# A change to a kernel

A Trainium2 kernel in raw Bass for eight cores. Each change is traced through the code before it is run; then its result is given, and at the end why.

## The inputs

From the reference program:

~~~python
kernel_name = 'mk_early_fusion_d1_tok_img4096_r4_9874d1'
~~~

The reference program's inputs, by name, type and shape, before any split over the cores:

~~~text
x: float32 [16, 128, 64, 2]
txt: float32 [16, 128, 1024]
L0_tok_log_dt: float32 [128]
L0_tok_B: float32 [128, 64, 2]
L0_tok_inv_A_real: float32 [128, 64]
L0_tok_A_imag: float32 [128, 64]
L0_attn_Win: float32 [128, 1024]
L0_attn_bin: float32 [128]
L0_attn_ln1_w: float32 [4, 128]
L0_attn_ln1_b: float32 [4, 128]
L0_attn_phz_re: float32 [4, 128]
L0_attn_phz_im: float32 [4, 128]
L0_attn_lc_re: float32 [4, 128]
L0_attn_lc_im: float32 [4, 128]
L0_attn_sc_lin: float32 [4, 128]
L0_attn_ln2_w: float32 [4, 128]
L0_attn_ln2_b: float32 [4, 128]
L0_attn_W1: float32 [4, 512, 128]
L0_attn_b1: float32 [4, 512]
L0_attn_W2: float32 [4, 128, 512]
L0_attn_b2: float32 [4, 128]
L0_attn_lnl_w: float32 [128]
L0_attn_lnl_b: float32 [128]
L0_attn_Wout: float32 [1024, 128]
L0_attn_bout: float32 [1024]
L0_ffn_gate_w: float32 [8, 1024]
L0_ffn_base_w: float32 [1024, 1024]
L0_ffn_base_b: float32 [1024]
L0_ffn_lora_A: float32 [8, 16, 1024]
L0_ffn_lora_B: float32 [8, 1024, 16]
~~~

## The kernel

This version passes the check below. Parts that the changes do not touch are left out, as marked.

~~~python
from contextlib import ExitStack
import numpy as np
import concourse.bass as bass
from concourse import mybir
F32 = mybir.dt.float32
F32R = mybir.dt.float32r
U32 = mybir.dt.uint32
ALU = mybir.AluOpType
ACT = mybir.ActivationFunctionType
AX = mybir.AxisListType
P = 128
CORES = 8
ALL_BATCH = 16
BATCH = ALL_BATCH // CORES
SEQ = 256
TOK = 128
VOC = 1024
KC = VOC // P
STATES = 64
DIM = 128
DFF = 512
FC = DFF // P
DEPTH = 4
EXPERTS = 8
RANK = 16
EPS = 1e-5
TILES = 2 * BATCH
# ... lines 28 to 38 left out
CA = BATCH * KC
POWERS = [P * a + NB * par for par in range(P // NB) for a in range(KC)]
# ... lines 41 to 48 left out
PI_IN = float(np.nextafter(np.float32(np.pi), np.float32(0)))
LN1_W, LN1_B, PHZ_RE, PHZ_IM, LC_RE, LC_IM, SC_LIN, LN2_W, LN2_B, B2, LNL_W, LNL_B = range(12)
N_VEC = 12
ER = EXPERTS * RANK
# ... lines 53 to 61 stand in the diff
WF_PIECE = N_WF // (LOADS * SPLITS)
assert WF_PIECE * LOADS * SPLITS == N_WF and WF_PIECE % 2 == 0
TILE_OF = [2 * b + 1 for b in range(BATCH)] + [2 * b for b in range(BATCH)]
assert BATCH == 2
# ... lines 66 to 71 left out
EARLY, EARLY_LAYERS = 8, 1
def double(eng, step, rot, products, layers, m, end):
    n_layers = layers.stop - layers.start
    while m < end:
        k = min(m, SEQ - 1 - m)
        here = lambda part: rot[:, part, layers, 1:1 + k]
        turn = lambda part: rot[:, part, layers, m:m + 1].to_broadcast([P, n_layers, k])
        part_of = lambda n: products[:, n, 0:n_layers * k].rearrange("p (l k) -> p l k", l=n_layers)
        step(*(eng.tensor_tensor(part_of(n), here(a), turn(b), ALU.mult)
               for n, (a, b) in enumerate(((0, 0), (1, 1), (0, 1), (1, 0)))))
        step(eng.tensor_tensor(rot[:, 0, layers, m + 1:m + 1 + k], part_of(0), part_of(1), ALU.subtract),
             eng.tensor_tensor(rot[:, 1, layers, m + 1:m + 1 + k], part_of(2), part_of(3), ALU.add))
        m *= 2
def double_one(eng, step, rot, products, l, m, end):
    while m < end:
        k = min(m, SEQ - 1 - m)
        here = lambda part: rot[:, part, l, 1:1 + k]
        turn = lambda part: rot[:, part, l, m:m + 1]
        step(*(eng.tensor_scalar(products[:, n, 0:k], here(1), turn(1 - n), None, ALU.mult) for n in range(2)))
        step(*(eng.scalar_tensor_tensor(rot[:, n, l, m + 1:m + 1 + k], here(0), turn(n), products[:, n, 0:k], ALU.mult, op)
               for n, op in enumerate((ALU.subtract, ALU.add))))
        m *= 2
def made(n, ring=RING):
    return n + (1 + ring)
def half(h):
    return slice(h * HALF, (h + 1) * HALF)
def half_made(n, h, ring=RING):
    return made(HALVES * n + h, HALVES * ring)
def free(n):
    return n + 1
def both_free(n):
    return HALVES * free(n)
def build(nc, log_dt, tok_a, tok_c, txt, win_n, bin_, vecs, b1, w1_t, w2_n, experts, row_bias, out):
    with ExitStack() as whole:
        def sb(ctx, name, shape, dt=F32):
            return ctx.enter_context(nc.sbuf_tensor(name, shape, dt))
        def psum(ctx, name, shape, dt=F32):
            return ctx.enter_context(nc.psum_tensor(name, shape, dt))
        def sem(ctx, name):
            return ctx.enter_context(nc.semaphore(name))
        hc = sb(whole, "hc", [P, BATCH, SEQ // P, DIM])
        row = sb(whole, "row", [P, TILES, VOC])
        ident = sb(whole, "ident", [P, P])
        center = sb(whole, "center", [P, P])
        center_sc = sb(whole, "center_sc", [P, DEPTH, P])
        minus_half = sb(whole, "minus_half", [P, 4])
        vec = sb(whole, "vec", [P, DEPTH, N_VEC])
        b1_sb = sb(whole, "b1_sb", [P, DEPTH, FC])
        w1 = sb(whole, "w1", [P, DEPTH, DFF])
        bin_row = sb(whole, "bin_row", [P, DIM])
        rot = sb(whole, "rot", [P, 2, DEPTH, SEQ])
        rotation_products = sb(whole, "rotation_products", [P, 4, P])
        rate = sb(whole, "rate", [P, DEPTH])
        kT = sb(whole, "kT", [P, CA, TOK])
        winc = sb(whole, "winc", [P, KC, DIM])
# ... lines 127 to 132 left out
        with ExitStack() as late:
            wf = sb(late, "wf", [P, 2, N_WF], F32R)
            layers_and_experts(nc, sb, psum, sem, experts, row_bias, row, hc, ident, center, center_sc, minus_half, vec, b1_sb,
                               w1, w2_raw, bin_row, rot, rotation_products, rate, state0, kT, winc, mv, wf, out)
def tokens_and_projection(nc, sb, psum, sem, log_dt, tok_a, tok_c, txt, win_n, bin_, vecs, b1, w1_t, w2_n,
                          hc, row, ident, center, center_sc, minus_half, vec, b1_sb, w1, w2_raw, bin_row, rot, rotation_products,
                          rate, state0, kT, winc, mv):
    with ExitStack() as ctx:
# ... lines 141 to 143 left out
        both = sb(ctx, "both", [P, 2, TOK, BATCH])
# ... lines 145 to 148 left out
        half = sb(ctx, "half", [P, DEPTH])
# ... lines 150 to 205 left out
        y2_made = sem(ctx, "y2_made")
# ... lines 207 to 242 left out
        def _(sp):
            sp.dma_start(ldt[:], log_dt.to_broadcast([P, TOK])).then_inc(par_in, 16)
            for part in (RE, IM):
                sp.dma_start(par[part], tok_a).then_inc(par_in, 16)
            sp.dma_start(vec[:], vecs).then_inc(vec_in, 16)
            for k in range(2):
                for part in (RE, IM):
                    sp.dma_start(c_in_sb[part, k], tok_c[k]).then_inc(c_in, 16)
            sp.dma_start(win[:], win_n).then_inc(win_in, 16)
            sp.dma_start(bin_sb[:], bin_).then_inc(win_in, 16)
            for b in range(BATCH):
                sp.dma_start(row[:, 2 * b + 1], txt[b]).then_inc(text_in[b], 16)
            sp.dma_start(b1_sb[:], b1).then_inc(ffn_in, 16)
            sp.dma_start(w1[:], w1_t).then_inc(ffn_in, 16)
            sp.dma_start(w2_raw[:], w2_n).then_inc(ffn_in, 16)
            sp.wait_ge(ffn_in, 48)
        @block.gpsimd
        def _(pool):
            count = [0]
            def step(*several):
                for ins in several:
                    count[0] += 1
                    ins.then_inc(pool_small, 1)
# ... lines 266 to 305 left out
            def expand_y(n):
# ... lines 307 to 310 left out
                pool.tensor_tensor(
                    y[:, n % RING_BLOCKS, 1], w_im[:, hs, NA:].unsqueeze(3).to_broadcast([P, H_BLOCK, NB1, NB0]),
                    n2[:, hs].unsqueeze(2).to_broadcast([P, H_BLOCK, NB1, NB0]), ALU.mult).then_inc(y2_made, 1)
# ... lines 314 to 326 left out
            pool.memset(half[:], 0.5).then_inc(consts, 1)
# ... lines 328 to 362 left out
        def _(dve):
            count = [0]
            def issue(ins):
                count[0] += 1
                ins.then_inc(dve_small, 1)
# ... lines 368 to 379 left out
            X, THETA, K, R, RHO, DT, EAR, T, OMT, EM1, E, S2, ER_, EI, PAR2, AR2, A2, Q, AR, TA = range(20)
# ... lines 381 to 411 left out
            dve.tensor_scalar(whole_turns, turns[:], ROUND, None, ALU.add).then_inc(rounded, 1)
# ... lines 413 to 417 left out
            dve.tensor_scalar(center[:], ident[:], -1.0 / DIM, None, ALU.add).then_inc(center_made, 1)
# ... lines 419 to 463 left out
            def expand(n):
# ... lines 465 to 480 left out
                dve.tensor_tensor(x[:, r], x_ps, x[:, r], ALU.add).then_inc(xs_made, 1)
# ... lines 482 to 492 left out
            def row_eps(at):
                dve.wait_ge(mv_made, at.stop)
                dve.tensor_scalar(var_eps[:, at], mv[:, at, 1], EPS, None, ALU.add).then_inc(ve_made, 1)
            def scale_items(i, of):
                dve.wait_ge(rstd_made, max(1, i - BATCH + 2))
                dve.scalar_tensor_tensor(place(hc, i), of, rstd[:, i:i + 1], bin_row[:], ALU.mult, ALU.add).then_inc(items_made, 1)
# ... lines 499 to 522 left out
        def _(act):
            X, THETA, K, R, RHO, DT, EAR, T, OMT, EM1, E, S2, ER_, EI = range(14)
# ... lines 525 to 530 left out
            act.activation(small[:, T], small[:, X], ACT.Tanh, scale=0.5).then_inc(act_small, 1)
# ... lines 532 to 534 left out
            def round_turns(q):
                act.wait_ge(turns_steps, q * TURN_STEPS + 1)
                act.wait_ge(dve_tables, TABLES * q)
                act.activation(whole_turns, turns[:], ACT.Copy, bias=ROUND).then_inc(rounded, 1)
            def sines(q):
# ... lines 540 to 544 left out
                def cosine(dst, part, at):
                    act.activation(dst, size_of_turn[part, :, at], ACT.Sin, scale=-TURN, bias=half_pi[part]).then_inc(trig_made, 1)
# ... lines 547 to 571 left out
            act.activation(winc[:].rearrange("p c d -> p (c d)"), win[:], ACT.Copy, scale=-1.0 / VOC, accum_out=win_mean[:]).then_inc(win_counted, 1)
            act.wait_ge(win_counted, 1)
            act.activation(win[:], win[:], ACT.Identity, bias=win_mean[:]).then_inc(win_centered, 1)
# ... lines 575 to 610 left out
        def _(pe):
            def expand(n):
# ... lines 613 to 616 left out
                pe.wait_ge(y2_made, n + 1)
# ... lines 618 to 632 left out
            def project(i):
# ... lines 634 to 639 left out
                for c in range(KC):
                    rows = xT[:, i, c] if i < BATCH else kT[:, (i - BATCH) * KC + c]
                    mm = pe.matmul(proj_bank[i], rows, winc[:, c], start=(c == 0), stop=(c == KC - 1))
                mm.then_inc(proj_done, 1)
            def center_weights():
                pe.wait_ge(center_made, 1)
                pe.wait_ge(win_centered, 1)
                for k, bank in enumerate(winc_bank):
                    for c in range(4):
                        at = slice((4 * k + c) * P, (4 * k + c + 1) * P)
                        mm = pe.matmul(bank[:, c], win[:, at], center[:], start=True, stop=True)
                    mm.then_inc(winc_done, 1)
# ... lines 652 to 654 left out
            def turn_text(k):
# ... lines 656 to 659 left out
                for c in range(4):
                    mm = pe.transpose(text_bank[k][:, c], row[:, 2 * b + 1, (4 * part + c) * P:(4 * part + c + 1) * P], ident[:])
# ... lines 662 to 665 left out
            center_weights()
# ... lines 667 to 675 left out
            for k in range(2):
                for c in range(4):
                    mm = pe.transpose(rows_bank[k][:, c], kT[:, 4 * k + c], ident[:])
                mm.then_inc(rows_turned, 1)
            project(BATCH)
def layers_and_experts(nc, sb, psum, sem, experts, row_bias, row, hc, ident, center, center_sc, minus_half, vec, b1_sb,
                       w1, w2_raw, bin_row, rot, rotation_products, rate, state0, kT, winc, mv, wf, out):
    with ExitStack() as ctx:
        def buf(name, shape, dt=F32):
# ... lines 685 to 693 stand in the diff
        xn = [buf(f"xn{n}", [P, CH, P]) for n in (1, 2)]
        w2c = buf("w2c", [P, DEPTH, FC, DIM])
# ... lines 696 to 701 stand in the diff
        y2 = buf("y2l", [P, SEQ])
        s = buf("s", [P, FC, SEQ])
        wf_raw = buf("wf_raw", [P, LOAD_RING - 1, SPLITS, WF_PIECE])
        bias = kT[:].rearrange("p a h -> p (a h)").rearrange("p (k v) -> p k v", k=2)
        late_stats = buf("late_stats", [P, HALVES, 6])
# ... lines 707 to 710 left out
        ag = buf("ag", [P, AG])
        z_hi = buf("z_hi", [P, RING, P], F32R)
        z_lo = buf("z_lo", [P, RING, P], F32R)
        r_stats = buf("r_stats", [P, HALVES, 6])
# ... lines 715 to 720 left out
        x_hi = buf("x_hi", [P, RING, VOC], F32R)
        x_lo = buf("x_lo", [P, RING, VOC], F32R)
# ... lines 723 to 734 left out
        banks = psum(ctx, "banks", [P, 8, 512])
        pair = lambda b: banks[:, b:b + 2].rearrange("p b v -> p (b v)")
        c_ps = [banks[:, b, 0:SEQ].rearrange("p (c d) -> p c d", c=CH) for b in (0, 3)]
        turned_y = banks[:, 1].rearrange("p (k l) -> p k l", k=2)
        gain = banks[:, 2].rearrange("p (k l) -> p k l", k=2)
        y = banks[:, 4, 0:SEQ]
        m_ps = [banks[:, 5 + j % 3, 0:SEQ] for j in range(FC)]
        low_ps = banks[:, 3, 0:P]
        level_ps = banks[:, 2, 0:1]
        ag_ps = banks[:, 0, 0:2 * AG].rearrange("p (k n) -> p k n", k=2)
        y_ps = pair(1)
        x_ps = pair(4)
        r_ps = pair(6)
        late_proj_ps = banks[:, 5, 0:P]
        late_rows_ps = [banks[:, b] for b in (6, 7)]
# ... lines 750 to 756 stand in the diff
        late_rows_turned = sem(ctx, "late_rows_turned")
        late_rows_moved = sem(ctx, "late_rows_moved")
        late_counted = sem(ctx, "late_counted")
        late_aggregated = sem(ctx, "late_aggregated")
        late_ve_made = sem(ctx, "late_ve_made")
        late_rstd_made = sem(ctx, "late_rstd_made")
        late_projected = sem(ctx, "late_projected")
        late_items_made = sem(ctx, "late_items_made")
        weights_done = sem(ctx, "weights_done")
        weights_made = sem(ctx, "weights_made")
# ... lines 767 to 776 left out
        y2_made = sem(ctx, "y2l_made")
        m_done = sem(ctx, "m_done")
        s_made = sem(ctx, "s_made")
        load_in = [sem(ctx, f"load_in{r}") for r in range(LOAD_RING)]
        rot_steps = sem(ctx, "rot_steps")
        rot_dve_steps = sem(ctx, "rot_dve_steps")
        late_rotations = sem(ctx, "late_rotations")
        eps_made = sem(ctx, "eps_made")
        hi_made = sem(ctx, "hi_made")
        lo_made = sem(ctx, "lo_made")
        lo_dve_made = sem(ctx, "lo_dve_made")
        z_made = sem(ctx, "experts_z_made")
# ... lines 789 to 794 stand in the diff
        r_counted = sem(ctx, "experts_r_counted")
        r_aggregated = sem(ctx, "experts_r_aggregated")
        r_ve_made = sem(ctx, "experts_r_ve_made")
        r_rstd_made = sem(ctx, "experts_r_rstd_made")
        bias_counted = sem(ctx, "bias_counted")
        wout_counted = sem(ctx, "wout_counted")
# ... lines 801 to 819 left out
        result_made = sem(ctx, "experts_result_made")
        x_constants = sem(ctx, "experts_constants")
        x_waited = sem(ctx, "experts_waited")
# ... lines 823 to 829 stand in the diff
            return i % 2 == 0
        shared = w2_raw[:].rearrange("p l f -> p (l f)")[:, 0:SPLITS * WF_PIECE].rearrange("p (k w) -> p k w", k=SPLITS)
        def place_of(load):
            r = load % LOAD_RING
            return wf_raw[:, r] if r < LOAD_RING - 1 else shared
        def piece(n):
# ... lines 836 to 841 stand in the diff
        def carry(eng):
            eng.sem_inc(x_waited, 1)
        @block.sync
        def _(sp):
# ... lines 846 to 863 stand in the diff
            for t in range(TILES):
                for h in range(HALVES):
                    sp.wait_ge(result_made, half_made(t, h))
                    sp.dma_start(out[t // 2, (t % 2) * P:(t % 2 + 1) * P, half(h)], row[:, t, half(h)]).then_inc(stored, 16)
            sp.wait_ge(stored, 16 * TILES * HALVES)
        @block.gpsimd
        def _(pool):
# ... lines 871 to 877 left out
            def split_low(n):
                raw, at = piece(n)
                pool.wait_ge(hi_made, n + 1)
                pool.tensor_tensor(wf[:, 1, at], raw, wf[:, 0, at].bitcast(F32), ALU.subtract).then_inc(lo_made, 1)
# ... lines 882 to 887 stand in the diff
                pool.wait_ge(r_ve_made, t + 1)
                pool.tensor_tensor(r_rstd[:, t:t + 1], r_ve[:], minus_half[:, 0:1], ALU.pow).then_inc(r_rstd_made, 1)
            def row_bias(t):
                if t == 0:
                    pool.wait_ge(bias_in[1], 16)
                pool.wait_ge(row_level_made, t + 1)
                pool.tensor_tensor(row[:, t], row[:, t], bias[:, 1], ALU.add).then_inc(h2_b_made, 1)
            def slot(t, p, after):
                if t == 0:
                    biased_row(TILES - 1)
# ... lines 898 to 900 left out
            pool.memset(eps_part[:], (EPS / DIM) ** 0.5).then_inc(eps_made, 1)
            count = [0]
            def step(*several):
                for ins in several:
# ... lines 905 to 913 stand in the diff
                    row_rstd(0, one)
                if two is not None:
                    row_rstd(1, two)
                if not first_leads(i):
                    row_rstd(0, one)
                for n, (layers, have, want) in enumerate(late.get(i, [])):
                    double(pool, step, rot, rotation_products, layers, have, want)
# ... lines 921 to 937 stand in the diff
            biased_row(2)
            row_bias(0)
            slots(pool, slot)
        @block.vector
        def _(dve):
            count = [0]
            def step(*several):
                for ins in several:
                    count[0] += 1
                    ins.then_inc(rot_dve_steps, 1)
                dve.wait_ge(rot_dve_steps, count[0])
# ... lines 949 to 953 left out
            def split_low(n):
                raw, at = piece(n)
                dve.wait_ge(hi_made, n + 1)
                dve.tensor_tensor(wf[:, 1, at], raw, wf[:, 0, at].bitcast(F32), ALU.subtract).then_inc(lo_dve_made, 1)
# ... lines 958 to 961 left out
            def copy_second(u):
                dve.wait_ge(var_made[1], u + 1)
                dve.wait_ge(centered[1], u + 1)
                if u == 0:
                    dve.wait_ge(weights_made, 1)
                dve.tensor_tensor(hc[:, u % BATCH], c_ps[u % BATCH], b2_row[:, u // BATCH].unsqueeze(1).to_broadcast([P, CH, P]),
                                  ALU.add).then_inc(copied[1], 1)
            def late_row_stats():
                for h in range(HALVES):
                    dve.wait_ge(late_rows_turned, h + 1)
                    dve.bn_stats(late_stats[:, h], late_rows_ps[h]).then_inc(late_counted, 1)
            def late_row_moments():
                dve.wait_ge(late_counted, HALVES)
                dve.bn_aggr(late_mv, late_stats[:].rearrange("p a b -> p (a b)")).then_inc(late_aggregated, 1)
                dve.wait_ge(late_aggregated, 1)
                dve.tensor_scalar(late_ve[:], late_mv[:, 1:2], EPS, None, ALU.add).then_inc(late_ve_made, 1)
            def late_tokens():
                dve.wait_ge(late_projected, 1)
                dve.wait_ge(late_rstd_made, 1)
                dve.scalar_tensor_tensor(place(hc, LATE_TOKENS), late_proj_ps, late_rstd[:], bin_row[:], ALU.mult, ALU.add
                                         ).then_inc(late_items_made, 1)
            def gate_pick(t):
# ... lines 984 to 988 left out
                dve.tensor_tensor(ag[:], ag_ps[:, 0], ag[:], ALU.add).then_inc(ag_added, 1)
                dve.wait_ge(ag_added, made(t, 1))
                carry(dve)
                dve.max(top[:], ag[:, ER:AG]).then_inc(gate_steps, 1)
# ... lines 993 to 995 left out
                dve.max_index(top_at[:], top[:], ag[:, ER:AG]).then_inc(gate_steps, 1)
# ... lines 997 to 1001 left out
            def gate_weigh(t):
                g = t * GATE_STEPS
                dve.wait_ge(ratio_made, t + 1)
                dve.tensor_scalar(share[:, 0:1], ratio[:], -1.0, 1.0, ALU.mult, ALU.add).then_inc(gate_steps, 1)
                dve.tensor_scalar(share[:, 1:2], ratio[:], 1.0, None, ALU.add).then_inc(gate_steps, 1)
                dve.wait_ge(gate_steps, g + 7)
                dve.tensor_scalar(weight[:], picked[:, 0], share[:, 0:1], None, ALU.mult).then_inc(gate_steps, 1)
            def low_rank(t):
                g = t * GATE_STEPS
                dve.wait_ge(gate_steps, g + 9)
                dve.scalar_tensor_tensor(weight[:], picked[:, 1], share[:, 1:2], weight[:], ALU.mult, ALU.add).then_inc(weight_made, 1)
# ... lines 1013 to 1016 left out
            def finish(t, p):
                dve.wait_ge(h2_b_made, made(t))
                for h in range(HALVES):
                    dve.wait_ge(r_done, half_made(t, h, 1))
                    dve.scalar_tensor_tensor(row[:, t, half(h)], r_ps[:, half(h)], r_rstd[:, t:t + 1], row[:, t, half(h)],
                                             ALU.mult, ALU.add).then_inc(result_made, 1)
# ... lines 1023 to 1028 left out
            def wout_level():
                dve.wait_ge(wout_counted, 2)
                dve.tensor_tensor(wout_mean, sums[:, 1:2], sums[:, 2:3], ALU.add).then_inc(wout_mean_made, 1)
            def row_level(t):
                dve.wait_ge(level_done, t + 1)
                if t == 0:
                    dve.wait_ge(bias_counted, 1)
# ... lines 1036 to 1041 stand in the diff
                    dve.wait_ge(y_done, half_made(t, h, 1))
                    dve.scalar_tensor_tensor(row[:, t, half(h)], y_ps[:, half(h)], level[:, t:t + 1], row[:, t, half(h)],
                                             ALU.subtract, ALU.add).then_inc(h2_made, 1)
            def row_stats(t):
                for h in range(HALVES):
                    dve.wait_ge(h2_made, half_made(t, h, 1))
                    dve.bn_stats(r_stats[:, h], row[:, t, half(h)]).then_inc(r_counted, 1)
                dve.wait_ge(r_counted, HALVES * (t + 1))
# ... lines 1050 to 1053 left out
                dve.tensor_scalar(r_ve[:], r_mv[:, 1:2], EPS, None, ALU.add).then_inc(r_ve_made, 1)
            def row_low(t, p, hs=range(HALVES)):
                for h in hs:
                    dve.wait_ge(x_hi_made, half_made(t, h))
                    dve.tensor_tensor(x_lo[:, p, half(h)], x_ps[:, half(h)], x_hi[:, p, half(h)].bitcast(F32), ALU.subtract
# ... lines 1059 to 1062 left out
            def slot(t, p, after):
                gate_pick(t)
                gate_weigh(t)
                low_rank(t)
# ... lines 1067 to 1078 left out
            for l in range(EARLY_LAYERS):
                double_one(dve, step, rot, rotated, l, SEQ // 4, SEQ)
            for i in range(UNITS):
                one, two = halves(i)
                if first_leads(i):
                    if one >= BATCH:
                        copy_first(one)
                    normalize(0, one)
                if two is not None:
                    copy_second(two)
                    normalize(1, two)
                if not first_leads(i):
                    if one >= BATCH:
                        copy_first(one)
# ... lines 1093 to 1106 stand in the diff
                for part in range(2):
                    dve.wait_ge(turned_y_made, one + 1)
                    dve.tensor_tensor_scan(gain[:, part], rate[:, l:l + 1].to_broadcast([P, SEQ]), turned_y[:, part],
                                           state0[:, part, l:l + 1], ALU.mult, ALU.add).then_inc(gain_made, 1)
                if i == 0:
                    late_tokens()
                if one > 0:
                    dve.wait_ge(centered[1], one)
# ... lines 1115 to 1122 stand in the diff
            dve.sem_inc(x_lo_made, HALVES * RING)
            dve.sem_inc(result_made, HALVES * RING)
            dve.wait_ge(x_constants, 1)
            normalize(0, UNITS)
            copy_second(UNITS - 1)
            normalize(1, UNITS - 1)
# ... lines 1129 to 1138 left out
            normalize(0, UNITS + 1)
# ... lines 1140 to 1142 left out
        def _(act):
            def variance(k, u):
# ... lines 1145 to 1147 left out
                for c in range(CH):
                    ins = act.activation(squares[k][:, c], c_ps[u % BATCH][:, c], ACT.Square, scale=DIM ** -0.5,
                                         bias=eps_part[:], accum_out=var[k][:, c:c + 1])
                ins.then_inc(var_made[k], 1)
            def split_high(n):
                load, k = divmod(n, SPLITS)
                raw, at = piece(n)
                if k == 0:
                    act.wait_ge(load_in[load % LOAD_RING], 16 * (load // LOAD_RING + 1))
                act.activation(wf[:, 0, at], raw, ACT.Copy).then_inc(hi_made, 1)
            def move_weights(k):
                act.wait_ge(weights_done, k + 1)
                dst = b2_row[:] if k == 0 else w2c[:, k - 1]
                act.activation(dst, weights_ps[k], ACT.Copy).then_inc(weights_made, 1)
            def scaled_second(u):
                l = u // BATCH
                act.wait_ge(turned[1], u + 1)
                if u > 0:
                    act.wait_ge(m_done, FC * u)
                act.activation(y2[:], t_ps(1, u), ACT.Identity, bias=vec[:, l, LN2_B:LN2_B + 1],
                               scale=vec[:, l, LN2_W:LN2_W + 1]).then_inc(y2_made, 1)
            def hidden_silu(u):
                l = u // BATCH
                for j in range(FC):
                    act.wait_ge(m_done, FC * u + j + 1)
                    if u > 0:
                        act.wait_ge(centered[0], BATCH + u)
                    act.activation(s[:, j], m_ps[j], ACT.Silu, bias=b1_sb[:, l, j:j + 1]).then_inc(s_made, 1)
            def ahead_z(t):
                u = UNITS + t // 2
                act.wait_ge(turned[0], u + 1)
                act.wait_ge(centered[1], UNITS)
                if t >= RING:
                    act.wait_ge(z_lo_made, t - RING + 1)
                act.activation(z[:, t % RING], t_ps(0, u)[:, (t % 2) * P:(t % 2 + 1) * P], ACT.Identity, bias=vec[:, 0, LNL_B:LNL_B + 1],
# ... lines 1183 to 1188 left out
            def ahead_x(t, p):
                act.wait_ge(ag_base_done, free(t))
                for h in range(HALVES):
                    act.wait_ge(x_turned, half_made(t, h, 1))
# ... lines 1193 to 1207 stand in the diff
                act.wait_ge(x_turned, both_free(t + 1))
                act.wait_ge(r_counted, HALVES * (t + 1))
                act.activation(row[:, t], row[:, t], ACT.Identity, bias=level[:, t:t + 1]).then_inc(row_level_made, 1)
# ... lines 1211 to 1227 left out
            for i in range(UNITS):
                one, two = halves(i)
                if first_leads(i):
                    variance(0, one)
                if two is not None:
                    variance(1, two)
                if not first_leads(i):
                    variance(0, one)
                if i == 0:
                    for h in range(HALVES):
                        act.wait_ge(late_counted, h + 1)
# ... lines 1239 to 1248 stand in the diff
                act.wait_ge(turned[0], one + 1)
                if one > 0:
                    act.wait_ge(turned_y_made, one)
                act.activation(y, t_ps(0, one), ACT.Silu, bias=vec[:, l, LN1_B:LN1_B + 1],
                               scale=vec[:, l, LN1_W:LN1_W + 1]).then_inc(y_made, 1)
                if two is not None and first_leads(i):
                    scaled_second(two)
                if i == 0:
                    for k in range(3):
# ... lines 1258 to 1269 stand in the diff
            ahead_z(0)
            ahead_z_hi(0)
            scaled_second(UNITS - 1)
# ... lines 1273 to 1279 stand in the diff
            slots(act, slot)
        @block.tensor
        def _(pe):
            def keep_clock(n, bank):
                for _ in range(n):
                    pe.matmul(banks[:, bank, SEQ:SEQ + P], ident[:], ident[:], start=True, stop=True)
# ... lines 1286 to 1289 left out
            def state_before_mix(u):
                pe.wait_ge(xn_made[0], u + 1)
                if u >= BATCH:
                    pe.wait_ge(copied[0], u - BATCH + 1)
                add_state(u % BATCH, False)
            def center_mix(u):
                for part, conv in enumerate((conv_re, conv_im)):
                    pe.wait_ge(conv_made, 2 * u + part + 1)
                    for c in range(CH):
                        mm = pe.matmul(c_ps[u % BATCH][:, c], conv[:, c * P:(c + 1) * P], center_sc[:, u // BATCH], start=False,
                                       stop=(part == 1 and c == CH - 1))
# ... lines 1301 to 1306 stand in the diff
                mm.then_inc(turned[k], 1)
            def center_weights(k):
                if k < 2:
                    pe.wait_ge(late_rows_moved, k + 1)
                else:
                    pe.wait_ge(weights_made, k - 1)
                for c in range(FC):
# ... lines 1314 to 1325 stand in the diff
            def state_before_back(u):
                pe.wait_ge(xn_made[1], u + 1)
                pe.wait_ge(copied[1], u + 1)
                add_state(u % BATCH, False)
            def back(u, js=range(FC)):
                l = u // BATCH
                for j in js:
                    pe.wait_ge(s_made, FC * u + j + 1)
                    for c in range(CH):
                        mm = pe.matmul(c_ps[u % BATCH][:, c], s[:, j, c * P:(c + 1) * P], w2c[:, l, j], start=False,
                                       stop=(j == FC - 1 and c == CH - 1))
                if js[-1] == FC - 1:
                    mm.then_inc(centered[0], 1)
            late_kT = kT[:, KC:2 * KC]
            def late_turn():
                per = KC // HALVES
                for h in range(HALVES):
# ... lines 1343 to 1345 left out
            def late_project():
                for c in range(KC):
                    mm = pe.matmul(late_proj_ps, late_kT[:, c], winc[:, c], start=(c == 0), stop=(c == KC - 1))
                mm.then_inc(late_projected, 1)
            def wide(dst, x_hi_c, x_lo_c, at, start, stop, hs=range(HALVES), x_lo_at=None):
                for k, (x, lo) in enumerate(((x_hi_c, False), (x_hi_c, True), (x_lo_c, False))):
                    if k == 2 and x_lo_at is not None:
                        pe.wait_ge(x_lo_made, x_lo_at)
                    for h in hs:
                        w = wf[:, int(lo), at + h * HALF:at + (h + 1) * HALF]
                        mm = pe.matmul(dst[:, half(h)], x, w, start=(start and k == 0), stop=(stop and k == 2))
# ... lines 1357 to 1364 stand in the diff
                pe.matmul(level_ps, z[:, t % RING], wout_mean, start=True, stop=True).then_inc(level_done, 1)
                pe.wait_ge(z_lo_made, t + 1)
                for h in range(HALVES):
                    if h == HALVES - 1:
                        pe.wait_ge(level_made, t + 1)
                    wide(y_ps, z_hi[:, t % RING], z_lo[:, t % RING], WF_OUT, True, True, [h]).then_inc(y_done, 1)
            def turn_rows(t, hs=range(HALVES)):
                pe.wait_ge(x_lo_made, HALVES * (t + RING))
                for h in hs:
                    pe.wait_ge(h2_made, half_made(t, h, 1))
                    for c in range(h * KC // HALVES, (h + 1) * KC // HALVES):
                        mm = pe.transpose(x_ps[:, c * P:(c + 1) * P], row[:, t, c * P:(c + 1) * P], ident[:])
                    mm.then_inc(x_turned, 1)
            def low_and_gate(t, p):
                pe.wait_ge(ag_added, free(t))
                for c in range(KC):
                    if c % (KC // HALVES) == 0:
                        pe.wait_ge(x_lo_made, half_made(t, c // (KC // HALVES)))
                    cs = slice(c * P, (c + 1) * P)
                    w = wf[:, :, WF_AG + c * AG:WF_AG + (c + 1) * AG]
                    if c == 0:
                        pe.matmul(ag_ps, x_hi[:, p, cs], w, start=True, stop=False)
                    pe.matmul(ag_ps[:, 0], x_lo[:, p, cs], w[:, 0], start=False, stop=False)
                    if c > 0:
# ... lines 1389 to 1394 stand in the diff
                for c in chunks:
                    cs = slice(c * P, (c + 1) * P)
                    mm = wide(r_ps, x_hi[:, p, cs], x_lo[:, p, cs], WF_BASE + c * VOC, c == 0, False, hs,
                              half_made(t, 0) if c == 0 else None)
                    if c == KC - 1 and hs[-1] == HALVES - 1:
# ... lines 1400 to 1406 left out
            def low_output(t, h):
                pe.wait_ge(low_lo_made, made(t, 1))
                wide(r_ps, low_hi[:], low_lo[:], WF_B, False, True, [h]).then_inc(r_done, 1)
            def slot(t, p, after):
# ... lines 1411 to 1413 left out
                if t == 0:
                    low_and_gate(t, p)
                    turn_normal(0, UNITS + 1)
# ... lines 1417 to 1425 left out
                for h in range(HALVES):
                    base(t, p, [7], [h])
                    low_output(t, h)
            for i in range(UNITS):
                one, two = halves(i)
                if i == 0:
# ... lines 1432 to 1457 stand in the diff
                    pe.wait_ge(late_items_made, 1)
                    first_of(1)
                center_mix(one)
                if two is not None and first_leads(i):
                    back(two)
            for n in (ag_done, low_turned):
                pe.sem_inc(n, 1)
            for n in (y_done, x_turned, r_done):
                pe.sem_inc(n, HALVES)
            pe.sem_inc(ag_base_done, RING)
            keep_clock(6, 4)
            turn_normal(0, UNITS)
            turn_normal(1, UNITS - 1)
            state_before_back(UNITS - 1)
            output(0)
            hidden(UNITS - 1)
            turn_rows(0, [0])
            back(UNITS - 1)
# ... lines 1476 to 1478 left out
def kernel(x, txt, L0_tok_log_dt, L0_tok_B, L0_tok_inv_A_real, L0_tok_A_imag, L0_attn_Win, L0_attn_bin,
           L0_attn_ln1_w, L0_attn_ln1_b, L0_attn_phz_re, L0_attn_phz_im, L0_attn_lc_re, L0_attn_lc_im,
           L0_attn_sc_lin, L0_attn_ln2_w, L0_attn_ln2_b, L0_attn_W1, L0_attn_b1, L0_attn_W2, L0_attn_b2,
           L0_attn_lnl_w, L0_attn_lnl_b, L0_attn_Wout, L0_attn_bout, L0_ffn_gate_w, L0_ffn_base_w,
# ... lines 1483 to 1485 left out
    arr = np.asarray
    per_layer = [L0_attn_ln1_w, L0_attn_ln1_b, L0_attn_phz_re, L0_attn_phz_im, L0_attn_lc_re, L0_attn_lc_im,
                 L0_attn_sc_lin, L0_attn_ln2_w, L0_attn_ln2_b, L0_attn_b2]
    once = [np.broadcast_to(arr(v), (DEPTH, DIM)) for v in (L0_attn_lnl_w, L0_attn_lnl_b)]
    def chunked(w):
        w = arr(w)
        return w.reshape(-1, P, w.shape[-1]).transpose(1, 0, 2)
    low_rank = np.concatenate([arr(L0_ffn_lora_A).reshape(EXPERTS * RANK, VOC), arr(L0_ffn_gate_w)], axis=0)
    laid_out = {
        "log_dt": arr(L0_tok_log_dt).reshape(1, TOK),
        "tok_a": np.stack([arr(L0_tok_inv_A_real).T, arr(L0_tok_A_imag).T, arr(L0_tok_B)[..., 0].T,
                           arr(L0_tok_B)[..., 1].T], axis=1),
        "win_n": arr(L0_attn_Win),
        "bin_": arr(L0_attn_bin).reshape(DIM, 1),
        "vecs": np.stack([arr(v) for v in per_layer] + once).transpose(2, 1, 0),
        "b1": arr(L0_attn_b1).reshape(DEPTH, FC, P).transpose(2, 0, 1),
# ... lines 1502 to 1508 stand in the diff
    by_core = []
    for core in range(CORES):
        mine = slice(core * BATCH, (core + 1) * BATCH)
        by_core.append({**laid_out, "tok_c": arr(x)[mine].transpose(3, 2, 1, 0), "txt": arr(txt)[mine]})
# ... lines 1513 to 1516 left out
    args.append(nc.dram_tensor("out", (BATCH, SEQ, VOC), F32, kind="ExternalOutput").ap())
# ... lines 1518 to 1521 left out
~~~

## The check

Each version is built for the chip and then run in the instruction-level simulator with its race detector on. The run must end, and the outputs must be finite and agree with the reference within bounds. A version can fail by a data race, a semaphore race, a deadlock, NaN or inf, wrong values, a read of memory that it has not written, or a refusal by the build. The simulator fills memory that was never written with NaN and refuses most reads of bytes that still belong to an earlier tile.

## Change 1, to the kernel above

~~~diff
--- before.py
+++ after.py
@@ -53,9 +53,9 @@
 AG = ER + EXPERTS
 HALF = 512
 HALVES = VOC // HALF
-WF_BASE, WF_AG = 0, KC * VOC
-WF_OUT = WF_AG + KC * AG
-WF_B = WF_OUT + VOC
+WF_OUT, WF_BASE = 0, VOC
+WF_AG = WF_BASE + KC * VOC
+WF_B = WF_AG + KC * AG
 N_WF = WF_B + VOC
 LOADS, SPLITS = DEPTH * BATCH, 3
 LOAD_RING = 4
@@ -685,9 +685,7 @@
             return sb(ctx, name, shape, dt)
         CH = SEQ // P
         UNITS = DEPTH * BATCH
-        PIECES = LOADS * SPLITS
-        GROUP = 4
-        assert PIECES == GROUP * (UNITS - 2)
+        assert LOADS == UNITS
         squares = [buf(f"squares{n}", [P, CH, P]) for n in (1, 2)]
         var = [buf(f"var{n}", [P, CH]) for n in (1, 2)]
         rstd = [buf(f"l_rstd{n}", [P, CH]) for n in (1, 2)]
@@ -696,6 +694,7 @@
         b2_row = buf("b2_row", [P, DEPTH, DIM])
         conv_im = buf("conv_im", [P, SEQ])
         rotated = conv_im[:].rearrange("p (k m) -> p k m", k=2)
+        rotated_late = kT[:, KC:KC + 2]
         conv_re = buf("conv_re", [P, SEQ])
         warm = buf("layers_warm", [P, 1])
         eps_part = buf("eps_part", [P, 1])
@@ -750,7 +749,7 @@
         weights_ps = [banks[:, 6 + k % 2].rearrange("p (c d) -> p c d", d=DIM) for k in range(1 + DEPTH)]
         def t_ps(k, u):
             if u < UNITS - 1:
-                return banks[:, 1 if k else 2, 0:SEQ]
+                return banks[:, 7, SEQ:2 * SEQ] if k else banks[:, 2, 0:SEQ]
             if k:
                 return banks[:, 4, SEQ:2 * SEQ] if u == UNITS - 1 else None
             return banks[:, 2, 0:SEQ] if u == UNITS - 1 else banks[:, 0 if u == UNITS else 3, SEQ:2 * SEQ]
@@ -789,6 +788,7 @@
         z_hi_made = sem(ctx, "experts_z_hi_made")
         z_lo_made = sem(ctx, "experts_z_lo_made")
         row_b_made = sem(ctx, "experts_row_b_made")
+        row_half_made = sem(ctx, "experts_row_half_made")
         y_done = sem(ctx, "experts_y_done")
         h2_made = sem(ctx, "experts_h2_made")
         h2_b_made = sem(ctx, "experts_h2_b_made")
@@ -823,7 +823,7 @@
         bias_in = [sem(ctx, f"experts_bias_in{k}") for k in range(2)]
         stored = sem(ctx, "stored")
         block = ctx.enter_context(nc.Block())
-        LATE_NEEDED = [0, 2, 4, 5]
+        LATE_NEEDED = [0, 1, 3, 4]
         def halves(i):
             return (i if i < UNITS else None), (i - 1 if i > 0 else None)
         def first_leads(i):
@@ -836,6 +836,8 @@
             load, k = divmod(n, SPLITS)
             return place_of(load)[:, k], slice(n * WF_PIECE, (n + 1) * WF_PIECE)
         GATE_STEPS = 9
+        POOL_LOWS, PIECES = SPLITS - 1, LOADS * SPLITS
+        ROT_DVE_STEPS = 4 * 2 * (EARLY_LAYERS + 1)
         def slots(eng, slot):
             for t in range(TILES):
                 slot(t, t % RING, min(2, TILES - 1 - t))
@@ -846,18 +848,16 @@
             def load_bias(k):
                 sp.dma_start(bias[:, k], row_bias[k:k + 1].to_broadcast([P, VOC])).then_inc(bias_in[k], 16)
             for n in range(LOADS):
-                if n == 1:
+                if n == LOAD_RING - 1:
                     load_bias(0)
-                if n == LOAD_RING - 1:
                     sp.wait_ge(weights_done, 1 + DEPTH)
                 if n == LOAD_RING + 1:
                     sp.wait_ge(late_projected, 1)
+                    sp.wait_ge(rot_dve_steps, ROT_DVE_STEPS)
                     load_bias(1)
                 if n >= LOAD_RING:
-                    done = SPLITS * (n - LOAD_RING + 1)
-                    sp.wait_ge(lo_made, done - done // GROUP)
-                    if done >= GROUP:
-                        sp.wait_ge(lo_dve_made, done // GROUP)
+                    sp.wait_ge(lo_made, POOL_LOWS * (n - LOAD_RING + 1))
+                    sp.wait_ge(lo_dve_made, n - LOAD_RING + 1)
                 at = SPLITS * WF_PIECE
                 sp.dma_start(place_of(n), experts[:, n * at:(n + 1) * at].rearrange("p (k w) -> p k w", k=SPLITS)
                              ).then_inc(load_in[n % LOAD_RING], 16)
@@ -882,6 +882,13 @@
             def late_row_rstd():
                 pool.wait_ge(late_ve_made, 1)
                 pool.tensor_tensor(late_rstd[:], late_ve[:], minus_half[:, 0:1], ALU.pow).then_inc(late_rstd_made, 1)
+            def biased_half(t, h):
+                pool.wait_ge(bias_in[0], 16)
+                ins = pool.tensor_tensor(row[:, t, half(h)], row[:, t, half(h)], bias[:, 0, half(h)], ALU.add)
+                if h == HALVES - 1:
+                    ins.then_inc(row_b_made, 1)
+                else:
+                    ins.then_inc(row_half_made, 1)
             def biased_row(t):
                 pool.tensor_tensor(row[:, t], row[:, t], bias[:, 0], ALU.add).then_inc(row_b_made, 1)
             def row_scale(t):
@@ -905,9 +912,8 @@
                     count[0] += 1
                     ins.then_inc(rot_steps, 1)
                 pool.wait_ge(rot_steps, count[0])
-            late = {0: [(slice(EARLY_LAYERS, DEPTH), SEQ // 8, SEQ // 4), (slice(1, 2), SEQ // 4, SEQ)],
-                    1: [(slice(2, DEPTH), SEQ // 4, SEQ // 2), (slice(2, 3), SEQ // 2, SEQ)],
-                    2: [(slice(3, 4), SEQ // 2, SEQ)]}
+            late = {0: [(slice(EARLY_LAYERS, DEPTH), SEQ // 8, SEQ // 4), (slice(2, DEPTH), SEQ // 4, SEQ // 2)],
+                    1: [(slice(2, 3), SEQ // 2, SEQ), (slice(3, 4), SEQ // 2, SEQ)]}
             for i in range(UNITS):
                 one, two = halves(i)
                 if first_leads(i):
@@ -921,17 +927,19 @@
                     pool.sem_inc(late_rotations, 1)
                     if i == 0 and n == 0:
                         late_row_rstd()
-                if i >= 2:
-                    for k in range(GROUP - 1):
-                        split_low((i - 2) * GROUP + k)
-                if i == UNITS - 1:
-                    pool.wait_ge(bias_in[0], 16)
-                    biased_row(0)
+                if i > 0:
+                    for k in range(POOL_LOWS):
+                        split_low((i - 1) * SPLITS + k)
+                if i >= UNITS - HALVES:
+                    biased_half(0, i - (UNITS - HALVES))
+            split_low(PIECES - SPLITS)
             pool.sem_inc(row_b_made, RING)
             pool.sem_inc(h2_b_made, RING)
             row_rstd(0, UNITS)
             row_rstd(1, UNITS - 1)
             pool.wait_ge(z_lo_made, 2)
+            for k in range(1, SPLITS):
+                split_low(PIECES - SPLITS + k)
             biased_row(1)
             row_scale(0)
             row_rstd(0, UNITS + 1)
@@ -1036,6 +1044,7 @@
                 at = TILE_OF.index(t)
                 dve.scalar_tensor_tensor(level[:, t:t + 1], level_ps, bias_mean, mv[:, at, 0:1], ALU.add, ALU.add).then_inc(level_made, 1)
             def residual(t):
+                dve.wait_ge(row_half_made, 1)
                 dve.wait_ge(row_b_made, made(t))
                 dve.wait_ge(level_made, t + 1)
                 for h in range(HALVES):
@@ -1093,14 +1102,10 @@
                     normalize(0, one)
                 if i == 0:
                     late_row_stats()
-                if i >= 2 and not first_leads(i):
-                    split_low((i - 1) * GROUP - 1)
                 l = one // BATCH
                 if one % BATCH == 0 and l >= EARLY_LAYERS:
                     dve.wait_ge(late_rotations, LATE_NEEDED[l])
                 dve.wait_ge(y_made, one + 1)
-                if two is not None:
-                    dve.wait_ge(y2_made, two + 1)
                 dve.tensor_tensor(turned_y, y.unsqueeze(1).to_broadcast([P, 2, SEQ]), rot[:, :, l], ALU.mult).then_inc(turned_y_made, 1)
                 if i == 0:
                     late_row_moments()
@@ -1115,8 +1120,12 @@
                 for part, conv in enumerate((conv_re[:], conv_im[:])):
                     dve.wait_ge(gain_made, 2 * one + part + 1)
                     dve.tensor_tensor(conv, gain[:, part], rot[:, part, l], ALU.mult).then_inc(conv_made, 1)
-                if i >= 2 and first_leads(i):
-                    split_low((i - 1) * GROUP - 1)
+                if i > 0:
+                    split_low(i * SPLITS - 1)
+                if i == 1:
+                    dve.wait_ge(late_projected, 1)
+                    dve.wait_ge(late_rotations, 1)
+                    double_one(dve, step, rot, rotated_late, 1, SEQ // 4, SEQ)
             for n in (ag_added, low_made, low_lo_made):
                 dve.sem_inc(n, 1)
             dve.sem_inc(h2_made, HALVES)
@@ -1193,15 +1202,15 @@
                     act.activation(x_hi[:, p, half(h)], x_ps[:, half(h)], ACT.Copy).then_inc(x_hi_made, 1)
             def bias_sum():
                 act.wait_ge(bias_in[0], 16)
+                act.wait_ge(wout_counted, 2)
                 act.activation(x_hi[:, 0], bias[:, 0], ACT.Copy, scale=1.0 / VOC, accum_out=bias_mean).then_inc(bias_counted, 1)
             def wout_sum(k):
                 if k == 0:
-                    act.wait_ge(bias_counted, 1)
-                    act.wait_ge(hi_made, PIECES)
+                    act.wait_ge(hi_made, SPLITS)
                 else:
                     act.wait_ge(wout_counted, 1)
-                    act.wait_ge(lo_made, PIECES - PIECES // GROUP)
-                    act.wait_ge(lo_dve_made, PIECES // GROUP)
+                    act.wait_ge(lo_made, POOL_LOWS)
+                    act.wait_ge(lo_dve_made, 1)
                 act.activation(x_hi[:, 0], wf[:, k, WF_OUT:WF_OUT + VOC].bitcast(F32), ACT.Copy, scale=1.0 / VOC,
                                accum_out=sums[:, 1 + k:2 + k]).then_inc(wout_counted, 1)
             def level_back(t):
@@ -1239,10 +1248,8 @@
                         act.activation(row[:, TILE_OF[LATE_TOKENS], half(h)], late_rows_ps[h], ACT.Copy).then_inc(late_rows_moved, 1)
                 if 1 <= i <= 2:
                     move_weights(2 + i)
-                if 0 < i < UNITS - 1:
-                    split_high((i - 1) * GROUP)
-                if i == UNITS - 1:
-                    wout_sum(0)
+                if i > 0:
+                    split_high(i * SPLITS)
                 if two is not None and not first_leads(i):
                     scaled_second(two)
                 l = one // BATCH
@@ -1258,12 +1265,14 @@
                         move_weights(k)
                 if two is not None:
                     hidden_silu(two)
-                if 0 < i < UNITS - 1:
-                    for k in range(1, GROUP):
-                        split_high((i - 1) * GROUP + k)
+                for k in range(1 if i > 0 else 0, SPLITS):
+                    split_high(i * SPLITS + k)
                 if i == 2:
+                    wout_sum(0)
+                if i == 3:
+                    wout_sum(1)
+                if i == UNITS - 1:
                     bias_sum()
-            wout_sum(1)
             act.sem_inc(x_hi_made, HALVES * RING)
             variance(0, UNITS)
             variance(1, UNITS - 1)
@@ -1273,7 +1282,7 @@
             ahead_z(1)
             ahead_z_hi(1)
             hidden_silu(UNITS - 1)
-            act.wait_ge(wout_counted, 2)
+            act.wait_ge(bias_counted, 1)
             ahead_x(0, 0)
             variance(0, UNITS + 1)
             level_back(0)
@@ -1301,6 +1310,8 @@
                 mm.then_inc(centered[1], 1)
             def turn_normal(k, u):
                 pe.wait_ge(xn_made[k], u + 1)
+                if k and u > 0:
+                    pe.wait_ge(s_made, FC * u)
                 dst = t_ps(k, u)
                 for c in range(CH):
                     mm = pe.transpose(dst[:, c * P:(c + 1) * P], xn[k][:, c], ident[:])
@@ -1314,12 +1325,12 @@
                     w = vec[:, c, B2:B2 + 1].to_broadcast([P, P]) if k == 0 else w2_raw[:, k - 1, c * P:(c + 1) * P]
                     mm = pe.matmul(weights_ps[k][:, c], w, center[:], start=True, stop=True)
                 mm.then_inc(weights_done, 1)
-            def hidden(u):
+            def hidden(u, js=range(FC)):
                 l = u // BATCH
                 pe.wait_ge(y2_made, u + 1)
                 if u > 0:
                     pe.wait_ge(s_made, FC * u)
-                for j in range(FC):
+                for j in js:
                     if j >= 3:
                         pe.wait_ge(s_made, FC * u + j - 2)
                     pe.matmul(m_ps[j], w1[:, l, j * P:(j + 1) * P], y2[:], start=True, stop=True).then_inc(m_done, 1)
@@ -1357,8 +1368,8 @@
                 return mm
             def output(t):
                 if t == 0:
-                    pe.wait_ge(lo_made, PIECES - PIECES // GROUP)
-                    pe.wait_ge(lo_dve_made, PIECES // GROUP)
+                    pe.wait_ge(lo_made, POOL_LOWS)
+                    pe.wait_ge(lo_dve_made, 1)
                     pe.wait_ge(wout_mean_made, 1)
                 pe.wait_ge(z_made, t + 1)
                 pe.wait_ge(h2_made, both_free(t))
@@ -1389,6 +1400,9 @@
                         mm = pe.matmul(ag_ps, x_hi[:, p, cs], w, start=False, stop=c == KC - 1)
                 mm.then_inc(ag_done, 1)
             def base(t, p, chunks, hs=range(HALVES)):
+                if t == 0 and chunks[0] == 0:
+                    pe.wait_ge(lo_made, PIECES - LOADS + 1)
+                    pe.wait_ge(lo_dve_made, LOADS - 1)
                 if chunks[0] == 0:
                     pe.wait_ge(result_made, HALVES * (t + RING))
                     pe.wait_ge(x_hi_made, half_made(t, 0))
@@ -1432,26 +1446,29 @@
                     first_of(0)
                     late_turn()
                     late_project()
-                if i == 1:
-                    center_weights(3)
-                if i == 2:
-                    center_weights(4)
-                if i >= 2:
-                    keep_clock(4 if i == 2 else 6, 7)
+                if 1 <= i <= 2:
+                    center_weights(2 + i)
                 if first_leads(i):
+                    if i >= 2:
+                        keep_clock(4, 6)
                     turn_normal(0, one)
-                if two is not None:
+                    state_before_mix(one)
+                    if two is not None:
+                        turn_normal(1, two)
+                        state_before_back(two)
+                        if i == 2:
+                            pe.wait_ge(weights_made, 3 + i)
+                        hidden(two)
+                else:
                     turn_normal(1, two)
                     state_before_back(two)
-                if not first_leads(i):
+                    if i == 1:
+                        pe.wait_ge(weights_made, 3 + i)
+                    hidden(two, [0])
                     turn_normal(0, one)
-                if two is not None:
-                    if i <= 2:
-                        pe.wait_ge(weights_made, 3 + i)
-                    hidden(two)
-                if two is not None and not first_leads(i):
+                    hidden(two, range(1, FC))
                     back(two)
-                state_before_mix(one)
+                    state_before_mix(one)
                 if i == 0:
                     for k in range(3):
                         center_weights(k)
@@ -1502,7 +1519,7 @@
         "w1_t": arr(L0_attn_W1).transpose(2, 0, 1),
         "w2_n": arr(L0_attn_W2).transpose(1, 0, 2),
         "experts": np.concatenate([chunked(w).reshape(P, -1) for w in (
-            arr(L0_ffn_base_w).T, low_rank.T, arr(L0_attn_Wout).T,
+            arr(L0_attn_Wout).T, arr(L0_ffn_base_w).T, low_rank.T,
             arr(L0_ffn_lora_B).transpose(0, 2, 1).reshape(EXPERTS * RANK, VOC))], axis=1),
         "row_bias": np.stack([arr(L0_attn_bout), arr(L0_ffn_base_b)]),
     }
~~~

### Trace

1. Hunks in order.
 - Offsets: WF_OUT=0, then BASE, AG, B.
 - PIECES assertion is replaced; `rotated_late = kT[:, KC:KC+2]` is new.
 - `t_ps(1,u)` for u<7 moves from bank 1 to bank 7, columns 256:512.
 - Semaphore `row_half_made` is new; LATE_NEEDED is [0,1,3,4]; POOL_LOWS and ROT_DVE_STEPS are new.
 - SP: bias load 0 moves to n=3; ring waits are restated.
 - Pool: `biased_half`, a new `late` table, a new split order.
 - DVE: `residual` gains a wait, the `y2_made` wait goes, one split per unit, layer 1 is doubled at i=1.
 - ACT: splits by load; `wout_sum` and `bias_sum` move.
 - PE: `turn_normal` gains an `s_made` wait, `hidden` takes js, `output`/`base` waits change, `keep_clock` moves to bank 6, unit order is rewritten.
 - Host: Wout is placed first.

2. Layout. AG=136, so WF_BASE=1024, WF_AG=9216, WF_B=10304, N_WF=11328, WF_PIECE=472 over 24 pieces. The host order Wout, base, low_rank, lora_B matches. WF_OUT ends at 1024, inside pieces 0 to 2 (1416). Consistent.

3. Are all 24 pieces split once? ACT: i=0 does 0..2, i does 3i..3i+2, up to 23. Pool: i=1 does 0,1; i=7 does 18,19; then 21, later 22,23: 17 pieces. DVE: `split_low(i * SPLITS - 1)` gives 2,5,...,20: 7 pieces. `base` waits 24-8+1=17 and 7, the full totals. Output's waits of 2 and 1 cover pieces 0 to 2.

4. Ring reuse. Load 4 overwrites slot 0 after lo_made>=2 and lo_dve>=1, exactly load 0's lows. Load 7 waits 8 and 4, covering loads 0 to 3. Load 3 goes into w2_raw after weights_done>=5, which PE reaches at the top of i=2; ACT first needs load 3 at i=3. No cycle appears.

5. Rotations. `double_one(…, 64, 256)` makes two trips (k=64, k=127) of 4 instructions, 8 per layer; two layers give 16 = ROT_DVE_STEPS. `rotated_late` is kT[:, 8:10], whose PE reads end before `late_projected`, which DVE awaits; bias 1 is loaded over it only after rot_dve_steps>=16. Pool's first entry brings layers 1 to 3 to 64, and DVE awaits `late_rotations` 1. Layer 2 needs entry 3 and layer 3 entry 4, as LATE_NEEDED says. Counts hold.

6. Row bias and sums. `biased_half` at i=6 and 7 covers both halves of row[:,0], and `residual` awaits both semaphores. `bias_sum` awaits wout_counted 2 before rewriting x_hi[:,0]; `ahead_x(0,0)` comes after bias_counted 1. Ordered.

7. AG pieces 19, 20, 21 for `low_and_gate(0)`: the function itself has no lo wait. Lines 1411 to 1413, which may place `base` first, are left out. Pool queues 19 and 21 before `row_rstd(0, UNITS)`. Left undecided.

8. New bank 7 for `t_ps(1,u)`. It shares the bank with m_ps[2] (columns 0:256). Could PE write it while ACT still reads m_ps[2] of the previous unit? `pe.wait_ge(s_made, FC * u)` closes that for u>0. Could `hidden` write m_ps[2] while ACT reads t_ps? `hidden` awaits y2_made u+1, which signals that read done.

9. Bank 7 has another tenant: `weights_ps = [banks[:, 6 + k % 2]...]`, four chunks of 128, so k=1 and k=3 fill all 512 columns of bank 7. At i=1 PE issues center_weights(3) into bank 7, then, as first_leads(1) is false, turn_normal(1,0). With u=0 the new wait is skipped; only xn_made[1]>=1 is awaited. The transposes write bank 7 columns 256:512, which are chunks 2 and 3 of weights_ps[3]. Has ACT copied them? ACT's i=1 order is variance(1,0), variance(0,1), move_weights(3). The printed chain to xn_made[1]=1 passes through variance(1,0), which comes before move_weights(3). The wait weights_made>=4 exists, but stands after turn_normal(1,two), before hidden. So the ACT read of bank 7 and the PE write to the same columns are unordered by any printed line.

10. Same question for `keep_clock`, now in bank 6. At i=2 PE runs center_weights(4), with 6 + 4%2 = bank 6, all 512 columns. first_leads(2) is true, so next comes `keep_clock(4, 6)`: four matmuls into `banks[:, 6, 256:384]` with start=True and no wait in between. That is chunk 2 of weights_ps[4]. ACT's move_weights(4) becomes eligible at weights_done 5, set by the last center_weights matmul, and may read the bank while or after PE overwrites chunk 2. weights_made>=5 is awaited only later, before hidden(1). In the earlier version bank 7 was used here, and its k=3 copy had been awaited in i=1. The Trainium skill's PSUM page says TensorE writing while ScalarE reads one bank × quadrant is a collision, and that the hardware does not arbitrate.

11. For even i of 4 and up, keep_clock on bank 6 follows the odd trip's back(two), whose s_made waits show that m_ps[1] has been read; those trips are clean.

12. Weighing. Steps 2 to 6 close and step 7 stays open but looks harmless. Step 9 (i=1) and step 10 (i=2) are each a PE write and an ACT read of the same PSUM columns with nothing ordering them. Step 10 overwrites w2c of layer 3 with an identity block if the simulator ran on, but the conflict itself comes first. The forecast is a data race on bank 7 at i=1, or bank 6 at i=2.

Verdict before the run: it fails with a data race (chance of passing: 4 in 100).

### Result

The version failed with a data race.

~~~text
PsumBankConflict: PSUM bank conflict (core 0): PE WRITE(banks) and the earlier Activation READ(banks) both use PSUM bank 7, partitions 0-31, and nothing orders them: the earlier instruction is Activation instruction #134 and engine PE is only synchronized with Activation instructions through #131.
Prior Instruction I-1667 : ACT Activation wait:S[weights_done]>=4 out=[dt.float32@w2c_set+1024:[[2048, 128], [1, 512]]] in=[dt.float32@banks_set+3584:[[4096, 128], [1, 512]], 0, 1, 0] func=ActivationFunctionType.Copy  update:S[weights_made]++1
Current Instruction I-2034 :  PE Matmult wait:S[xn_made2]>=1 out=[dt.float32@banks_set+3840:[[4096, 128], [1, 128]]] in=[dt.float32@ident_set:[[128, 128], [1, 128]], dt.float32@xn2_set:[[256, 128], [1, 128]]] start_tensor_calc=True stop_tensor_calc=True is_transpose=True tile_size=(128, 128) tile_position=(0, 0) 
~~~

## Trying a fix

Step 9 found it: Activation instruction #134, I-1667, is `move_weights(3)` reading bank 7, while I-2034 is the transpose of `turn_normal(1, 0)`, ordered only through #131. Step 10's bank 6 slip is the same. Both writes need `weights_made` at `3 + i` right after `center_weights(2 + i)`.

~~~diff
--- before.py
+++ after.py
@@ -1449,4 +1449,5 @@
                 if 1 <= i <= 2:
                     center_weights(2 + i)
+                    pe.wait_ge(weights_made, 3 + i)
                 if first_leads(i):
                     if i >= 2:
@@ -1457,12 +1458,8 @@
                         turn_normal(1, two)
                         state_before_back(two)
-                        if i == 2:
-                            pe.wait_ge(weights_made, 3 + i)
                         hidden(two)
                 else:
                     turn_normal(1, two)
                     state_before_back(two)
-                    if i == 1:
-                        pe.wait_ge(weights_made, 3 + i)
                     hidden(two, [0])
                     turn_normal(0, one)
~~~

The copies raise `weights_made` to 4 and 5, so each bank is read before `turn_normal(1, 0)` or `keep_clock(4, 6)` writes it. ACT runs two `variance` calls first; their inputs come from PE work of earlier trips, so no cycle is seen, though lines 1145 to 1147 are left out. The larger risk is a hidden fault, such as in the low-piece order that step 7 left undecided. Passing looks more likely than not. Chance of passing: 76 in 100.

The patched version passed the check.

The pass fits the cause at i=1. No run tested the i=2 half alone, and the patched version was not run on a chip. It cures both conflicts by moving existing waits and takes back none of the change. PE gives up the overlap of the two copies with its transposes and state additions. At i=2, `keep_clock(4, 6)` could instead follow the old wait before `hidden(two)`. The forecast of no cycle rests partly on left-out lines 1145 to 1147.

## Why change 1 failed

The Trainium skill's PSUM page gives the rule: a TensorE write and a ScalarE read of one bank × quadrant must not coincide, or a collision error and wrong data result. Before the change, `t_ps(1, 0)` lay in bank 1, and the copy out of bank 7 was awaited before `hidden(0)` and before the `keep_clock` of i=2. A chip running the failing version is exposed to that harm, including wrong chunks in layer 2's w2c; it was not run there.

The trace in hindsight. The forecast was right, and step 9 decided it.

Recounted and standing: N_WF 11328, WF_PIECE 472, 17 Pool and 7 DVE pieces, 16 rotation steps.

Step 10's second conflict at i=2 was not reached by the failing run. The patched version orders it too, and its pass does not show separately that the check would have reported it. Step 12 states its harm too firmly: the identity block can reach only one chunk of layer 3's w2c, and it does so only where `keep_clock(4, 6)` writes before `move_weights(4)` has read that chunk, which the code does not fix either way.

Step 7 rested on left-out lines 1411 to 1413, and step 12 judged that it "looks harmless". The failing run does not settle it. The patched version keeps that order and passes the simulator, no more.

To carry over. When a PSUM tile moves to another bank, list every tenant of that bank, one-time weight preparation included, and check the first trips, where a `u > 0` guard skips the new wait and the tenant's copy-out wait may come only after the new write.
